# A change to a kernel

A Trainium2 kernel in raw Bass. Each change is traced through the code before it is run; then its result is given, and at the end why.

## The inputs

From the reference program:

~~~python
kernel_name = 'mk_xattn_ffn_d2_seqx_r8_87b434'
~~~

The reference program's inputs, by name, type and shape:

~~~text
x: float32 [32, 64, 512]
ctx_4096: float32 [32, 64, 512]
L0_xattn_Wq: float32 [512, 4096]
L0_xattn_bq: float32 [4096]
L0_xattn_Wkv: float32 [512, 2048]
L0_xattn_bkv: float32 [2048]
L0_xattn_Wo: float32 [4096, 512]
L0_xattn_bo: float32 [512]
L0_ffn_gate_w: float32 [512, 8]
L0_ffn_up_w: float32 [512, 1024]
L0_ffn_down_w: float32 [1024, 512]
L0_ffn_fc1_w: float32 [512, 256]
L0_ffn_fc2_w: float32 [256, 512]
L0_ffn_expert_w: float32 [256, 256]
L0_ffn_ln_gamma: float32 [512]
L0_ffn_ln_beta: float32 [512]
L1_xattn_wq: float32 [512, 512]
L1_xattn_wk: float32 [128, 512]
L1_xattn_wv: float32 [128, 512]
L1_xattn_wo: float32 [512, 512]
L1_xattn_ln_w: float32 [512]
L1_ffn_W_gate: float32 [512, 8]
L1_ffn_b_gate: float32 [8]
L1_ffn_W_e: float32 [8, 512, 512]
L1_ffn_b_e: float32 [8, 512]
~~~

## The kernel

This version passes the check below. Parts that the changes do not touch are left out, as marked.

~~~python
from collections import namedtuple
from contextlib import ExitStack
import concourse.bass as bass
from concourse import mybir
F32 = mybir.dt.float32
F16 = mybir.dt.float16
U32 = mybir.dt.uint32
ACT = mybir.ActivationFunctionType
ALU = mybir.AluOpType
AX = mybir.AxisListType
ds = bass.ds
P = 128
D = 512
KC = D // P
NTOK = 32 * 64
NT = NTOK // P
NC = 4
# ... lines 18 to 30 left out
PS = 64.0
SC0 = UN2 * P ** -0.5
SC1 = UN2 * HD1 ** -0.5
# ... lines 34 to 37 left out
def w(eng, sem, value):
    if not (isinstance(value, int) and value <= 0):
        eng.wait_ge(sem, value)
Place = namedtuple("Place", "qs PT ks qT kT V E PP on onh oT yn b_q b_kv b_tq b_tk b_s b_tp b_pv b_to b_y")
WQ, UP0, UP1, SMALL, DN0, DN1, FC2KV, WO = range(8)
PIECES = (WQ, UP0, UP1, SMALL, DN0, DN1, FC2KV, WO, 8, 9, 12, 13, 10, 11, 14, 15)
def build(nc, x, ctxT, wB, wX, biasB, bo, gam, bet, lnw, be, bg, w_split, out):
    with ExitStack() as stack:
        def sb(name, cols, dt=F16):
            return stack.enter_context(nc.sbuf_tensor(name, [P, cols], dt))[:, :]
        def sem(name):
            return stack.enter_context(nc.semaphore(name))
        banks = [stack.enter_context(nc.psum_tensor(f"bank{i}", [P, 512], F32))[:, :] for i in range(8)]
        banks16 = [b.bitcast(F16) for b in banks]
        X = sb("X", NT * D, F32).rearrange("p (t d) -> p t d", t=NT)
# ... lines 53 to 56 left out
        AW = sb("AW", 10240)
# ... lines 58 to 60 left out
        ident = sb("ident", P)
# ... lines 62 to 68 left out
        smx = sb("smx", 3 * 16, F32)
# ... lines 70 to 95 left out
        PPb = AW[:, 2048:4096].rearrange("p (k s m) -> p k s m", s=2, m=64)
        PTb = AW[:, 4096:6144]
# ... lines 98 to 133 left out
        REST = Place(qs=heads(R4[:, 4096:6144]), PT=R4[:, 4096:6144], ks=kheads(R4[:, 6144:7168]), qT=qturned(R4[:, 7168:9216]),
                     kT=kturned(R4[:, 9216:10240]), V=vhalves(R4[:, 10240:10752]), E=exps(R4[:, 10752:12800].bitcast(F32)),
                     PP=phalves(R2[:, 16384:18432]), on=R4[:, 12800:13312].bitcast(F32), onh=ohalves(R5[:, 0:512]),
                     oT=oturned(R5[:, 512:1024]), yn=yn, b_q=0, b_kv=1, b_tq=(4, 5), b_tk=6, b_s=(0, 1),
                     b_tp=((4, 5), (4, 5)), b_pv=6, b_to=7, b_y=0)
        TILE1 = REST._replace(qT=qturned(R3[:, 3072:4096].bitcast(F16)), kT=kturned(R3[:, 1024:1536].bitcast(F16)),
                              PP=phalves(R3[:, 2048:3072].bitcast(F16)), onh=ohalves(R2[:, 16384:17408].bitcast(F32)),
                              oT=oturned(R2[:, 17408:18432].bitcast(F32)), yn=R3[:, 2560:3072], b_tq=(5, 0), b_tk=1)
        yn2 = R3[:, 1536:2048]
        y_last = R2[:, 15360:16384].bitcast(F32)
        T20 = parts(R1, 0, KC, P)
        TILE0 = Place(qs=heads(R1[:, 1024:3072]), PT=R1[:, 1024:3072], ks=kheads(R1[:, 3072:4096]), qT=qturned(R1[:, 4096:6144]),
                      kT=kturned(R1[:, 6144:7168]), V=vhalves(R1[:, 7168:7680]), E=exps(R3[:, 0:1024]),
# ... lines 147 to 152 stand in the diff
            return REST
        raw_in = [sem("raw_in0"), sem("raw_in1")]
        x_in = [sem(f"x_in{c}") for c in range(NC)]
        const_in, gb_in, out_done = sem("const_in"), sem("gb_in"), sem("out_done")
        be_in = {e: sem(f"be_in{e}") for e in range(0, NE, 2)}
        w_scaled, w_hi, w_lo = sem("w_scaled"), sem("w_hi"), sem("w_lo")
        w0_hi, w0_lo = sem("w0_hi"), sem("w0_lo")
        kv0_in, q0_in, o0_in, ctx0_in, bias_in = (sem(n) for n in ("kv0_in", "q0_in", "o0_in", "ctx0_in", "bias_in"))
        ctx_hi, ctx_lo = sem("ctx_hi"), sem("ctx_lo")
        id_zero, id_ready, bias_ready, bo_added = sem("id_zero"), sem("id_ready"), sem("bias_ready"), sem("bo_added")
        n_bn, n_mv, n_arg, n_ln, n_r0, n_a, n_a2, n_b, n_r = (sem("n_" + s) for s in "bn mv arg ln r0 a a2 b r".split())
        n_xn, n_hi, n_lo, n_turned, n_stored = (sem("n_" + s) for s in "xn hi lo turned stored".split())
# ... lines 165 to 171 stand in the diff
        g_mm, g_top, g_sum = sem("g_mm"), sem("g_top"), sem("g_sum")
        f_mm, f_rt, f_y, f_t, f_g, f_b, f_add = (sem("f_" + s) for s in "mm rt y t g b add".split())
        y_bn, y_mv, y_arg, y_ln, y_r0, y_a, y_a2, y_b, y_r = (sem("y_" + s) for s in "bn mv arg ln r0 a a2 b r".split())
        a_q, a_qhi, a_qlo, a_kv, a_kvhi, a_klo, a_kdup = (sem("a_" + s) for s in "q qhi qlo kv kvhi klo kdup".split())
        q_in, k_in, pr_in = [sem("q_in0"), sem("q_in1")], sem("k_in"), sem("pr_in")
        a_tq, a_tqev, a_tk, a_tkev = (sem("a_" + s) for s in "tq tqev tk tkev".split())
        b_s, b_max, b_sub, b_exp, b_sum, b_rec, b_phi, b_plo = (
            sem("b_" + s) for s in "s max sub exp sum rec phi plo".split())
        b_t, b_tev, b_o, b_on, b_ohi, b_olo = (sem("b_" + s) for s in "t tev o on ohi olo".split())
        a_to, a_toev, a_y, a_add = (sem("a_" + s) for s in "to toev y add".split())
        r_mm, r_lg, r_top, r_idx, r_f, r_m1, r_m2, r_mask = (sem("r_" + s) for s in "mm lg top idx f m1 m2 mask".split())
        e_mm, e_bias, e_rel, e_acc, x_done = (sem(s) for s in "e_mm e_bias e_rel e_acc x_done".split())
        z_ready = sem("z_ready")
        st_out = sem("st_out")
        z0_ready = sem("z0_ready")
        up_in, fc1_in, ex_in, dn_in, fc2_in = (sem(n) for n in ("up_in", "fc1_in", "ex_in", "dn_in", "fc2_in"))
        wq_in, wkv_in, wo_in, g1_in = sem("wq_in"), sem("wkv_in"), sem("wo_in"), sem("g1_in")
        we_in = [sem(f"we_in{e}") for e in range(NE)]
        waits_passed = sem("waits_passed")
# ... lines 191 to 196 left out
        def attn_stat(n):
            return n * 2 + 30 if not isinstance(n, int) or n > 1 else (28, 33)[n]
        def ffn_stat(n):
            return n * 2 + 35 if not isinstance(n, int) or n < NT - 2 else 48 + n
        def attn_turn(n):
            return n * 2 + 31 if not isinstance(n, int) or n > 0 else 28
        def chunk_first(c):
            return c * TC + NT + TC + (1 if c == 2 else 0)
        def tile_root(n):
            return 7 if isinstance(n, int) and n == attn_stat(0) else n - 24
        def chunk_root_of(c):
            return c + 6 if c == 2 else c + 5
        def ffn_turn(n):
            return n * 2 + 34 if not isinstance(n, int) or n < NT - 1 else 63
# ... lines 211 to 215 left out
        def _(sp):
            def x_chunk(c):
                sp.dma_start(X[:, c * TC:(c + 1) * TC, :],
# ... lines 219 to 223 left out
            def kp(k):
                return k[1] if isinstance(k, tuple) else k % 2
# ... lines 226 to 249 left out
            def spare(k, x, conv_before):
                piece(k, wX[ds(x, 1)].rearrange("a p n -> (a p) n") if not isinstance(x, int) else wX[x], conv_before)
            def store(x, conv):
                sp.wait_ge(w_lo, conv + 1)
                dst = w_split[ds(x, 1)].rearrange("a p n -> (a p) n") if not isinstance(x, int) else w_split[x]
# ... lines 255 to 312 left out
            sp.wait_ge(b_s, 4)
# ... lines 314 to 324 left out
            def turn_q(n):
                sp.wait_ge(a_qlo, n + 1)
                sp.wait_ge(b_s, n * 2)
# ... lines 328 to 332 left out
            def turn_p(n, b):
                sp.wait_ge(b_plo, n * 2 + b + 1)
                sp.wait_ge(b_o, n * 2 + b)
                sp.dma_start_transpose(blocks(REST.PT), REST.PP.rearrange("p k s m -> p (k s m)")).then_inc(pr_in, 16)
            def store_out(n):
                sp.wait_ge(x_done, n + 1)
                sp.dma_start(out[n * P:(n + 1) * P, :], X[:, n, :]).then_inc(out_done, 16)
# ... lines 340 to 352 left out
        def _(pool):
            g = nc.gpsimd
            g.memset(ident, 0.0).then_inc(id_zero, 1)
            pool.wait_ge(id_zero, 1)
            g.affine_select(out=ident, in_=ident, compare_op=ALU.not_equal, fill=1.0, base=0,
# ... lines 358 to 360 left out
            def split(conv, src, hi, lo, scale=WS, row_scale=None):
                if row_scale is None:
                    g.tensor_scalar(src, src, scale, 1.0, ALU.mult, ALU.mult).then_inc(w_scaled, 1)
                else:
                    for k in range(KC):
                        last = g.tensor_scalar(src[:, k * D:(k + 1) * D], src[:, k * D:(k + 1) * D],
                                               row_scale[:, k:k + 1], scale, ALU.mult, ALU.mult)
                    last.then_inc(w_scaled, 1)
                alone(pool, w_scaled, conv + 1)
                g.tensor_scalar(hi, src, 1.0, 1.0, ALU.mult, ALU.mult).then_inc(w_hi, 1)
                pool.wait_ge(w_hi, conv + 1)
                rest(src, hi, lo)
            def rest(src, hi, lo):
                for a in range(0, src.shape[1], FINE):
                    q = slice(a, a + FINE)
                    last = g.tensor_tensor(lo[:, q], src[:, q], hi[:, q], ALU.subtract)
# ... lines 377 to 386 left out
            def add_bo(c):
                pool.wait_ge(y_add, (c + 1) * TC)
                for t in range(c * TC, (c + 1) * TC):
                    g.tensor_tensor(X[:, t, :], X[:, t, :], bob, ALU.add).then_inc(bo_added, 1)
# ... lines 391 to 394 left out
            g.tensor_scalar(biases, biases, WS, 1.0, ALU.mult, ALU.mult).then_inc(bias_ready, 1)
# ... lines 396 to 400 left out
            def spare_piece(conv, slot, arrivals, stored, row_scale=None):
                alone(pool, raw_in[slot], arrivals * 16)
                src, hi, lo = raw[:, slot, :], staged[:, 0:2048], staged[:, 2048:4096]
                if row_scale is None:
                    g.tensor_scalar(src, src, WS, 1.0, ALU.mult, ALU.mult).then_inc(w_scaled, 1)
                else:
                    for k in range(KC):
                        last = g.tensor_scalar(src[:, k * D:(k + 1) * D], src[:, k * D:(k + 1) * D],
                                               row_scale[:, k:k + 1], WS, ALU.mult, ALU.mult)
# ... lines 410 to 413 left out
                g.tensor_scalar(hi, src, 1.0, 1.0, ALU.mult, ALU.mult).then_inc(w_hi, 1)
# ... lines 415 to 451 left out
            def add_experts(n):
                for e in range(1, NE):
# ... lines 454 to 456 left out
                    g.tensor_tensor(acc, acc, tmp[:, e % 2, :], ALU.add).then_inc(e_acc, 1)
                pool.wait_ge(e_acc, n * (NE - 1) + NE - 1)
                xt = X[:, ds(n, 1), :].rearrange("p a d -> p (a d)")
                g.tensor_tensor(xt, xt, acc, ALU.add).then_inc(x_done, 1)
# ... lines 461 to 463 left out
        def newton(dve, s, k, n, sem_r0, sem_a, sem_a2, sem_b, sem_r):
            v_, r0, a_, b_, r_ = (s[:, m * k:(m + 1) * k] for m in (0, 2, 3, 4, 5))
            dve.wait_ge(sem_r0, n + 1)
            nc.vector.tensor_tensor(a_, v_, r0, ALU.mult).then_inc(sem_a, 1)
            dve.wait_ge(sem_a, n + 1)
            nc.vector.tensor_tensor(b_, a_, r0, ALU.mult).then_inc(sem_a2, 1)
            dve.wait_ge(sem_a2, n + 1)
            nc.vector.tensor_scalar(a_, b_, -0.5, 1.5, ALU.mult, ALU.add).then_inc(sem_b, 1)
            dve.wait_ge(sem_b, n + 1)
            nc.vector.tensor_tensor(r_, r0, a_, ALU.mult).then_inc(sem_r, 1)
            dve.wait_ge(sem_r, n + 1)
        def root(act, s, k, n, sem_arg, sem_ln, sem_r0):
# ... lines 476 to 478 left out
            nc.scalar.activation(s[:, 2 * k:3 * k], s[:, k:2 * k], ACT.Exp, scale=-0.5).then_inc(sem_r0, 1)
# ... lines 480 to 486 left out
        def chunk_var(dve, c, first=None):
# ... lines 488 to 492 left out
            nc.vector.tensor_scalar(croot[:, 0:TC], cmv[:, :, 1], EPS, None, ALU.add).then_inc(n_arg, 1)
# ... lines 494 to 497 left out
        def chunk_xn(dve, n, t, xt, buf):
            if t >= 2:
                dve.wait_ge(n_lo, n - 1)
            nc.vector.tensor_scalar(buf[:, t % 2, :], xt, cmv[:, t, 0:1], croot[:, 5 * TC + t:5 * TC + t + 1],
                                    ALU.subtract, ALU.mult).then_inc(n_xn, 1)
        def tile_lo(dve, n, par, src, turned=None):
            dve.wait_ge(n_hi, n + 1)
            w(dve, n_turned, n - 1 if turned is None else turned)
            nc.vector.tensor_tensor(xs[:, par, 1, :], src, xs[:, par, 0, :], ALU.subtract).then_inc(n_lo, 1)
        def tile_hi(act, n, par, src, turned=None):
            act.wait_ge(n_xn, n + 1)
            w(act, n_turned, n - 1 if turned is None else turned)
            nc.scalar.activation(xs[:, par, 0, :], src, ACT.Copy).then_inc(n_hi, 1)
        def tile_turn(pe, n, par, bank, stored):
            pe.wait_ge(n_lo, n + 1)
            w(pe, n_stored, stored)
            for sk in range(2 * KC):
                last = pe.transpose(banks16[bank][:, sk * P:(sk + 1) * P],
                                    xs[:, par, sk // KC, (sk % KC) * P:(sk % KC + 1) * P], ident)
            last.then_inc(n_turned, 1)
        def tile_store(act, n, bank, dst):
            act.wait_ge(n_turned, n + 1)
            nc.scalar.activation(dst, banks16[bank][:, 0:2 * KC * P].rearrange("p (a n) -> p a n", a=2 * KC),
                                 ACT.Copy).then_inc(n_stored, 1)
        def norm_stats(dve, n, par, xt, rms=False):
# ... lines 523 to 527 left out
            nc.vector.tensor_scalar(s[:, 8:9], s[:, 7:8], 1.0 + EPS if rms else 1.0, EPS * EPS if rms else EPS,
                                    ALU.mult, ALU.add).then_inc(n_arg, 1)
        def norm_root(act, n, par):
            root(act, stat[:, 16 * par + 8:16 * par + 14], 1, tile_root(n), n_arg, n_ln, n_r0)
        def norm_apply(dve, n, par, xt, buf):
            s = stat[:, 16 * par:16 * par + 16]
            newton(dve, s[:, 8:14], 1, tile_root(n), n_r0, n_a, n_a2, n_b, n_r)
            nc.vector.tensor_scalar(buf, xt, s[:, 6:7], s[:, 13:14], ALU.subtract, ALU.mult).then_inc(n_xn, 1)
        def n_is_first(n):
            return isinstance(n, int) and n == 0
        def has(n, back):
            return not isinstance(n, int) or 0 <= n - back < NT
        def x_tile(n):
            return X[:, n, :] if isinstance(n, int) else X[:, ds(n, 1), :].rearrange("p a d -> p (a d)")
        @block.tensor
        def _(pe):
# ... lines 544 to 556 left out
            def b_proj(s, c, par, j, place=None):
                n = s * 6 + (j if place is None else place)
                w(pe, p_lo, n - 1)
                if isinstance(s, int) and 0 < s < NC and j == 4:
                    pe.wait_ge(ctx_lo, s + 1)
                if j < 5:
                    W_ = WBq[par] if j < 4 else WBkv[par]
                    src = XT if j < 4 else CT
                    cols = slice(j * P, (j + 1) * P) if j < 4 else slice(0, P)
# ... lines 566 to 569 left out
                        last = group3(banks[1][:, t * P:(t + 1) * P],
                                      [(lambda p, k=k: CT[:, c, p, k, t * P:(t + 1) * P],
                                        lambda p, k=k: WBkv[par][:, p, k, P:2 * P]) for k in range(KC)], None)
                    last.then_inc(p_mm, 1)
            def b_scores(s, hf):
                for blk in range(8):
                    b, hp = 4 * hf + blk // 2, blk % 2
                    last = group3(banks[2 + hf][:, blk * 64:(blk + 1) * 64],
# ... lines 578 to 591 stand in the diff
                    pe.wait_ge(o_lo, s * 4 + jb - 1)
                elif not (isinstance(s, int) and s == 0):
                    pe.wait_ge(y_add, s * 4 + jb - 1)
                out_v = banks[6 + jb % 2].rearrange("p (h b l) -> p h b l", h=HG, b=2)
                for bb in range(2):
                    b = 2 * jb + bb
                    for p in range(2):
                        last = pe.matmul(out_v[:, :, bb, :], V[:, b, p, :],
                                         PTb[:, b * 256:(b + 1) * 256], start=(p == 0), stop=(p == 1))
                last.then_inc(o_mm, 1)
            def b_out(s, par, t):
                pe.wait_ge(o_lo, s * 4 + (3 if t == 0 else 4))
                if isinstance(s, int) and s == 0 and t == 0:
# ... lines 605 to 615 left out
            def ffn_job(c, q):
# ... lines 617 to 619 left out
                if isinstance(c, int) and c == 0 and kind != UP:
# ... lines 621 to 631 left out
            def b_step(s, c, par, last, norm=None, split=None):
                def turn(t):
                    if norm is not None:
                        tile_turn(pe, norm + t, t % 2, 2 + t % 2, norm + t - 1)
                pe.wait_ge(p_lo, 6 if isinstance(s, int) and s == 0 else s * 6 + 5)
                b_scores(s, 0)
                b_scores(s, 1)
                early = isinstance(s, int) and s < 2
                def out(t):
                    if not (isinstance(s, int) and s <= 2):
                        b_out(s - 1, par if c > 0 else 1 - par, t)
# ... lines 643 to 650 stand in the diff
                    turn(1)
                    b_pv(s, 2)
                    b_pv(s, 3)
                    b_out(s, par, 0)
                    b_out(s, par, 1)
                    turn(2)
                    turn(3)
                    b_out(s, par, 2)
# ... lines 659 to 661 left out
                def proj(j):
                    b_proj(s + 1, (c + 1) % NC, par if c < NC - 1 else 1 - par, j)
                if split is not None:
                    pe.wait_ge(w_lo, split)
                out(0)
                out(1)
                proj(0)
                out(2)
# ... lines 670 to 677 stand in the diff
                proj(4)
                b_pv(s, 2)
                b_pv(s, 3)
                proj(5)
                if early:
                    for t in range(TC):
                        b_out(s, par, t)
                        if t % 2 == 0:
                            turn(t)
                            turn(t + 1)
# ... lines 688 to 691 left out
            for place, j in enumerate(FIRST):
# ... lines 693 to 712 left out
            def ffn_down(c, t):
                if t >= 2:
                    pe.wait_ge(f_y, c * TC + t - 1)
                tt = slice(t * P, (t + 1) * P)
                if t == 0 and isinstance(c, int):
# ... lines 718 to 723 left out
            def ffn_fc2(t):
                tt = slice(t * P, (t + 1) * P)
                group3(banks[7 if t % 2 == 0 else 3], [(lambda p, k=k: eoT[:, p, k, tt], lambda p, k=k: Wfc2[:, p, k, :])
                                                       for k in range(2)], f_mm)
            def ffn_chunk(c):
# ... lines 729 to 739 left out
                for t in range(TC):
                    if ahead and t == 1:
                        pe.wait_ge(a_qlo, 1)
# ... lines 743 to 747 left out
                    ffn_fc2(t)
                    if ahead and t == 2:
                        pe.wait_ge(n_stored, n + 3)
                        turn_k(0)
                    if t < 2:
                        for u in (2 * t, 2 * t + 1):
                            tile_turn(pe, n + u, u % 2, 4 + u % 2, n + (u - 1))
                pe.wait_ge(n_stored, n + TC)
# ... lines 756 to 761 stand in the diff
            def turn_q(n):
                pe.wait_ge(a_qlo, n + 1)
                pl = home(n)
                for t in range(16):
                    bank, k = pl.b_tq[t // 8], t % 8
                    last = pe.transpose(banks16[bank][:, k * P:(k + 1) * P],
                                        pl.qs[:, 2 * t:2 * t + 2].rearrange("p h s d -> p (h s d)"), ident)
                last.then_inc(a_tq, 1)
            def turn_k(n):
                pe.wait_ge(a_kdup, n + 1)
                for g in range(NG):
                    last = pe.transpose(banks16[home(n).b_tk][:, g * P:(g + 1) * P], home(n).ks[:, g].rearrange("p j s d -> p (j s d)"), ident)
                last.then_inc(a_tk, 1)
            def scores(n, b):
                if b == 0:
                    w(pe, a_add, n)
                    pe.wait_ge(a_kvhi, n + 1)
                    pe.wait_ge(a_klo, n + 1)
                    if n < 2:
                        pe.wait_ge(a_tqev, n + 1)
# ... lines 782 to 796 stand in the diff
            def turn_p(n, b):
                pe.wait_ge(b_plo, n * 2 + b + 1)
                if b == 1:
                    pe.wait_ge(b_tev, n * 2 + 1)
                for blk in range(16):
                    last = pe.transpose(banks16[home(n).b_tp[b][blk // 8]][:, (blk % 8) * P:(blk % 8 + 1) * P],
                                        home(n).PP[:, blk].rearrange("p s m -> p (s m)"), ident)
                last.then_inc(b_t, 1)
            def weigh_v(n, b):
                if n < 2:
                    pe.wait_ge(b_tev, n * 2 + b + 1)
# ... lines 808 to 811 left out
                pl = home(n)
                for blk in range(16):
                    g = blk % NG
                    for p in range(2):
                        last = pe.matmul(banks[pl.b_pv][:, blk * 16:(blk + 1) * 16], pl.PT[:, blk * P:(blk + 1) * P],
                                         pl.V[:, b, p, g * 16:(g + 1) * 16], start=(p == 0), stop=(p == 1))
                last.then_inc(b_o, 1)
            def turn_o(n):
                pe.wait_ge(b_olo, n * 2 + 2)
                for b in range(2):
                    for p in range(2):
                        for q in range(2):
                            k = b * 4 + p * 2 + q
                            last = pe.transpose(banks16[home(n).b_to][:, k * P:(k + 1) * P], home(n).onh[:, b, p, q * P:(q + 1) * P], ident)
# ... lines 826 to 831 stand in the diff
                pe.wait_ge(n_stored, ffn_turn(n) + 1)
                group3(banks[7][:, 0:NE], [(lambda p, k=k: tt[:, p, k, :], lambda p, k=k: Wg1[:, p, k, :])
                                           for k in range(KC)], r_mm)
            def expert(n, e, tt):
                if isinstance(n, int) and n == 0:
                    pe.wait_ge(we_in[e], 16)
                    pe.wait_ge(f_y, NT)
                if not (isinstance(n, int) and n == 0 and e < 2):
# ... lines 840 to 945 left out
        def _(act):
            sc = nc.scalar
# ... lines 948 to 950 left out
            def w0_part(dst, src):
                sc.activation(dst, src, ACT.Copy, scale=WS).then_inc(w0_hi, 1)
# ... lines 953 to 955 left out
            sc.activation(CT[:, 0, 0].rearrange("p k n -> p (k n)"), raw[:, 1, :], ACT.Copy).then_inc(ctx_hi, 1)
            chunk_root(act, 0)
            def bias_col(g, a):
                return biases[:, ds(g + a, 1)] if not isinstance(g, int) else biases[:, g + a:g + a + 1]
            def proj_hi(s, g, j, place=None):
                alone(act, p_mm, s * 6 + (j if place is None else place) + 1)
                if j < 4:
                    sc.activation(qT[:, 0, :, j, :], banks[j % 2].rearrange("p (b l) -> p b l", l=64), ACT.Identity, bias=bias_col(g * HG, j)).then_inc(p_hi, 1)
                elif j == 4:
                    sc.activation(kT[:, 0, :], banks[0], ACT.Identity, bias=bias_col(g, 32)).then_inc(p_hi, 1)
                else:
                    v = banks[1].rearrange("p (t d) -> p t d", t=TC)
                    for odd in range(2):
                        for half in range(2):
                            last = sc.activation(V[64 * half:64 * half + 64, odd:BC:2, 0, :],
                                                 v[64 * odd:64 * odd + 64], ACT.Copy, scale=UN)
                    last.then_inc(p_hi, 1)
            def o_part(s, g, jb):
                alone(act, o_mm, s * 4 + jb + 1)
                sc.activation(oT[:, 0, :, jb * P:(jb + 1) * P], banks[6 + jb % 2].rearrange("p (h n) -> p h n", h=HG), ACT.Identity,
                              bias=bias_col(g, 40)).then_inc(o_hi, 1)
            def b_step(s, g, gn, last, norm=None):
# ... lines 978 to 983 left out
                def turned_x(t):
                    if norm is not None and norm < NT:
                        x_turned(norm + t, t)
                    elif norm is not None:
                        tile_store(act, norm + t, 2 + t % 2, T1[:, :, :, t * P:(t + 1) * P].rearrange("p s k n -> p (s k) n"))
                def exp(hf):
                    act.wait_ge(s_sub, s * 2 + hf + 1)
                    e = Eb[:, 8 * hf:8 * hf + 8, :]
# ... lines 992 to 1009 stand in the diff
                    o_part(s, g, 1)
                    turned_x(0)
                    turned_x(1)
                    o_part(s, g, 2)
                    o_part(s, g, 3)
                    hi(2)
                    hi(3)
                    turned_x(2)
                    turned_x(3)
                    return
                early = isinstance(s, int) and s < NC - 1
                exp(0)
                exp(1)
                if early:
                    proj(0)
                phi(0)
# ... lines 1026 to 1039 stand in the diff
                o_part(s, g, 0)
                o_part(s, g, 1)
                hi(0)
                proj(4)
                hi(1)
                o_part(s, g, 2)
                o_part(s, g, 3)
                proj(5)
# ... lines 1048 to 1053 left out
            def q0_half(h):
                cols = slice(256 * h, 256 * h + 256)
# ... lines 1056 to 1095 left out
            def job(c, q):
                kind, m = JOBS[q]
                act.wait_ge(u_mm, c * 12 + q + 1)
                if kind == UP:
                    sc.activation(rel[:, m % 2, :], banks[q % 2], ACT.Relu, scale=UN).then_inc(u_rel, 1)
                    act.wait_ge(u_sq, c * 8 + m + 1)
                    sc.activation(hT[:, 0, m, :], h32, ACT.Copy).then_inc(u_hi, 1)
                else:
                    dst = (xlT if kind == FC1 else eoT)[:, 0, m, :]
                    sc.activation(dst, banks[q % 2], ACT.Copy, scale=UN).then_inc(u_hi, 1)
# ... lines 1106 to 1141 left out
            def expert(n, e):
# ... lines 1143 to 1147 left out
                sc.activation(dst, tmp[:, e % 2, :], ACT.Relu, scale=msk[:, 16 + e:17 + e]).then_inc(e_rel, 1)
            def project_hi(n):
                pl = home(n)
                act.wait_ge(a_q, n + 1)
                q = banks[pl.b_q].rearrange("p (h d) -> p h d", h=32)
                sc.activation(pl.qs[:, :, 0, :], q, ACT.Copy)
                sc.activation(pl.qs[:, :, 2, :], q, ACT.Copy).then_inc(a_qhi, 1)
                act.wait_ge(a_kv, n + 1)
                k = banks[pl.b_kv][:, 0:P].rearrange("p (g d) -> p g d", g=NG)
                sc.activation(pl.ks[:, :, 0, 0, :], k, ACT.Copy)
                sc.activation(pl.ks[:, :, 0, 1, :], k, ACT.Copy)
                for b in range(2):
                    for half in range(2):
                        last = sc.activation(pl.V[64 * half:64 * half + 64, b, 0, :],
                                             banks[pl.b_kv][64 * b:64 * b + 64, P:2 * P], ACT.Copy, scale=UN)
                last.then_inc(a_kvhi, 1)
            def turned_q(n):
                pl = home(n)
                act.wait_ge(a_tq, n + 1)
                for h in range(2):
                    last = sc.activation(pl.qT[:, :, 8 * h:8 * h + 8, :].rearrange("p b t l -> p t b l"),
                                         banks16[pl.b_tq[h]].rearrange("p (t b l) -> p t b l", t=8, b=2), ACT.Copy)
                last.then_inc(a_tqev, 1)
            def turned_k(n):
                act.wait_ge(a_tk, n + 1)
# ... lines 1173 to 1185 stand in the diff
                    act.wait_ge(b_o, n * 2 + 1)
                for h in range(2):
                    last = sc.activation(home(n).PT[:, h * 1024:(h + 1) * 1024], banks16[home(n).b_tp[b][h]], ACT.Copy)
                last.then_inc(b_tev, 1)
            def out_hi(n, b):
                act.wait_ge(b_on, n * 2 + b + 1)
                sc.activation(home(n).onh[:, b, 0, :], home(n).on, ACT.Copy).then_inc(b_ohi, 1)
            def turned_o(n):
                act.wait_ge(a_to, n + 1)
                for b in range(2):
                    last = sc.activation(home(n).oT[:, :, :, b * 64:(b + 1) * 64],
                                         banks16[home(n).b_to][:, b * 512:(b + 1) * 512].rearrange("p (s u l) -> p s u l", s=4, u=2),
                                         ACT.Copy)
# ... lines 1199 to 1291 left out
        def _(dve):
# ... lines 1293 to 1297 left out
            def w0_rest(n, dst, src, hi):
                dve.wait_ge(w0_hi, n)
                v.scalar_tensor_tensor(out=dst, in0=src, scalar=WS, in1=hi, op0=ALU.mult, op1=ALU.subtract).then_inc(w0_lo, 1)
            w0_rest(1, WBkv[0][:, 1].rearrange("p k n -> p (k n)"), raw_kv0, WBkv[0][:, 0].rearrange("p k n -> p (k n)"))
            dve.wait_ge(ctx_hi, 1)
            v.tensor_tensor(CT[:, 0, 1].rearrange("p k n -> p (k n)"), raw[:, 1, :],
                            CT[:, 0, 0].rearrange("p k n -> p (k n)"), ALU.subtract).then_inc(ctx_lo, 1)
            def q0_rest(h):
                cols = slice(256 * h, 256 * h + 256)
# ... lines 1307 to 1320 left out
            def bias_col(g, a):
                return biases[:, ds(g + a, 1)] if not isinstance(g, int) else biases[:, g + a:g + a + 1]
            def lo(dst, src, bias, hi, done):
                v.scalar_tensor_tensor(out=dst, in0=src, scalar=bias, in1=hi, op0=ALU.add, op1=ALU.subtract).then_inc(done, 1)
            def proj_lo(s, g, j, place=None):
# ... lines 1326 to 1328 left out
                elif j == 4:
                    lo(kT[:, 1, :], banks[0], bias_col(g, 32), kT[:, 0, :], p_lo)
                else:
                    vv = banks[1].rearrange("p (t d) -> p t d", t=TC)
                    for odd in range(2):
                        h = slice(64 * odd, 64 * odd + 64)
                        last = v.scalar_tensor_tensor(out=V[0:64, odd:BC:2, 1, :], in0=vv[h], scalar=UN,
                                                      in1=V[h, odd:BC:2, 0, :], op0=ALU.mult, op1=ALU.subtract)
                    last.then_inc(p_lo, 1)
            def b_step(s, c, g, gn, last, norm=None, first_again=False):
                first = None if norm is None else norm % NT
                def stats():
                    if isinstance(s, int) and s == NG * NC - 2:
                        chunk_stats(dve, NC, x_tile)
                    elif norm is not None:
# ... lines 1344 to 1355 left out
                def blocks(hf):
                    return slice(8 * hf, 8 * hf + 8)
                def wide(cols):
                    return cols.unsqueeze(2).to_broadcast([P, 8, 64])
                def shift(hf):
                    n = s * 2 + hf + 1
                    S = banks[2 + hf].rearrange("p (k m) -> p k m", m=64)
                    dve.wait_ge(s_mm, n)
                    v.tensor_reduce(smx[:, blocks(hf)], S, AX.X, ALU.max).then_inc(s_max, 1)
                    dve.wait_ge(s_max, n)
                    v.tensor_tensor(Eb[:, blocks(hf), :], S, wide(smx[:, blocks(hf)]), ALU.subtract).then_inc(s_sub, 1)
                def prob(hf):
                    n = s * 2 + hf + 1
                    sums, recs = smx[:, 16 + 8 * hf:24 + 8 * hf], smx[:, 32 + 8 * hf:40 + 8 * hf]
                    dve.wait_ge(s_exp, n)
                    v.tensor_reduce(sums, Eb[:, blocks(hf), :], AX.X, ALU.add).then_inc(s_sum, 1)
# ... lines 1372 to 1374 left out
                    v.scalar_tensor_tensor(out=Eb[:, blocks(hf), :], in0=Eb[:, blocks(hf), :], scalar=PS,
                                           in1=wide(recs), op0=ALU.mult, op1=ALU.mult).then_inc(s_prob, 1)
                def plo(hf):
                    dve.wait_ge(s_phi, s * 2 + hf + 1)
                    v.tensor_tensor(PPb[:, blocks(hf), 1, :], Eb[:, blocks(hf), :], PPb[:, blocks(hf), 0, :],
                                    ALU.subtract).then_inc(s_plo, 1)
                def olo(jb):
                    dve.wait_ge(o_hi, s * 4 + jb + 1)
                    cols = slice(jb * P, (jb + 1) * P)
                    lo(oT[:, 1, :, cols], banks[6 + jb % 2].rearrange("p (h n) -> p h n", h=HG), bias_col(g, 40),
                       oT[:, 0, :, cols], o_lo)
                def add(s, c, t):
                    dve.wait_ge(y_mm, s * 4 + t + 1)
                    if t == 0 and not isinstance(s, int) and not first_again:
                        dve.wait_ge(bo_added, (c + 1) * TC)
                    xt = x_tile(c * TC + t)
                    v.scalar_tensor_tensor(out=xt, in0=banks[6 + t % 2], scalar=UN2, in1=xt,
                                           op0=ALU.mult, op1=ALU.add).then_inc(y_add, 1)
                if last:
                    shift(0)
                    add(s - 1, c - 1, 0)
                    shift(1)
                    prob(0)
                    add(s - 1, c - 1, 1)
# ... lines 1399 to 1401 left out
                    add(s - 1, c - 1, 2)
                    add(s - 1, c - 1, 3)
# ... lines 1404 to 1415 left out
                    add(s, c, 0)
                    xlo(2)
                    xlo(3)
                    for t in range(1, TC):
                        add(s, c, t)
                    return
                early = isinstance(s, int) and s < 2
                def add_last(t):
                    if not (isinstance(s, int) and s <= 2):
                        add(s - 1, (c - 1) % NC, t)
# ... lines 1426 to 1428 left out
                if isinstance(s, int) and s < NC - 1:
# ... lines 1430 to 1436 left out
                if not (isinstance(s, int) and s < NC - 1):
# ... lines 1438 to 1440 left out
                if isinstance(s, int) and s < NC - 1:
                    proj(1)
                    dve.wait_ge(ctx_hi, s + 2)
                    v.tensor_tensor(CT[:, s + 1, 1].rearrange("p k n -> p (k n)"), raw[:, s % 2, :],
                                    CT[:, s + 1, 0].rearrange("p k n -> p (k n)"), ALU.subtract).then_inc(ctx_lo, 1)
                stats()
                if not (isinstance(s, int) and s < NC - 1):
# ... lines 1448 to 1462 left out
                if early:
                    xnorm(2)
                    add(s, c, 0)
                    xlo(2)
                    add(s, c, 1)
                    xnorm(3)
                    xlo(3)
                    add(s, c, 2)
                    add(s, c, 3)
# ... lines 1472 to 1501 left out
            def y_tile(n):
                return y_last if isinstance(n, int) and n == NT - 1 else yn
            def y_stats(n):
# ... lines 1505 to 1509 left out
                v.tensor_scalar(ystat[:, 8:9], ystat[:, 7:8], EPS, None, ALU.add).then_inc(y_arg, 1)
            def y_norm(n):
                newton(dve, ystat[:, 8:14], 1, n, y_r0, y_a, y_a2, y_b, y_r)
                y = y_tile(n)
                v.tensor_scalar(y, y, ystat[:, 6:7], ystat[:, 13:14], ALU.subtract, ALU.mult).then_inc(f_t, 1)
                dve.wait_ge(f_t, n + 1)
                v.tensor_tensor(y, y, gamb, ALU.mult).then_inc(f_g, 1)
            def y_add_to_x(n):
                y = y_tile(n)
                dve.wait_ge(f_g, n + 1)
                v.tensor_tensor(y, y, betb, ALU.add).then_inc(f_b, 1)
                dve.wait_ge(f_b, n + 1)
                v.tensor_tensor(x_tile(n), x_tile(n), y, ALU.add).then_inc(f_add, 1)
            def job(c, q):
# ... lines 1524 to 1526 left out
                if kind == UP:
                    dve.wait_ge(u_rel, c * 8 + m + 1)
                    w(dve, u_lo, c * 12 + q)
                    v.tensor_tensor(h32, rel[:, m % 2, :], rel[:, m % 2, :], ALU.mult).then_inc(u_sq, 1)
                    dve.wait_ge(u_hi, c * 12 + q + 1)
                    v.tensor_tensor(hT[:, 1, m, :], h32, hT[:, 0, m, :], ALU.subtract).then_inc(u_lo, 1)
                else:
                    dst = xlT if kind == FC1 else eoT
                    dve.wait_ge(u_hi, c * 12 + q + 1)
                    v.scalar_tensor_tensor(out=dst[:, 1, m, :], in0=banks[q % 2], scalar=UN,
                                           in1=dst[:, 0, m, :], op0=ALU.mult, op1=ALU.subtract).then_inc(u_lo, 1)
            def gate_sums(c):
# ... lines 1539 to 1543 left out
                for t in range(TC):
                    mm = v.tensor_scalar(rsum[:, t:t + 1], m8[:, t * NE:t * NE + 1],
                                         m8[:, t * NE + 1:t * NE + 2], UN2, ALU.add, ALU.mult)
                mm.then_inc(g_sum, 1)
            def y_of(c, t):
# ... lines 1549 to 1554 left out
                v.tensor_scalar(part, banks[bf], rsum[:, t:t + 1], None, ALU.mult).then_inc(f_rt, 1)
                dve.wait_ge(f_rt, n + 1)
                v.scalar_tensor_tensor(out=y_tile(n), in0=banks[bd], scalar=UN, in1=part, op0=ALU.mult, op1=ALU.add).then_inc(f_y, 1)
# ... lines 1558 to 1601 left out
            def mask_of(n):
                dve.wait_ge(r_mm, n + 1)
                v.scalar_tensor_tensor(out=lgt, in0=banks[7][:, 0:NE], scalar=UN, in1=bgb,
                                       op0=ALU.mult, op1=ALU.add).then_inc(r_lg, 1)
# ... lines 1606 to 1612 left out
                v.tensor_scalar(msk[:, 0:8], iota8, idxf[:, 0:1], 0.5, ALU.is_equal, ALU.mult).then_inc(r_m1, 1)
                v.tensor_scalar(msk[:, 8:16], iota8, idxf[:, 1:2], 0.5, ALU.is_equal, ALU.mult).then_inc(r_m2, 1)
# ... lines 1615 to 1617 left out
                v.tensor_tensor(msk[:, 16:24], msk[:, 0:8], msk[:, 8:16], ALU.add).then_inc(r_mask, 1)
            def expert(n, e):
                if isinstance(n, int) and n == 0 and e in (0, 2, 4):
# ... lines 1621 to 1626 left out
                elif e > 2:
# ... lines 1628 to 1630 left out
                v.scalar_tensor_tensor(out=tmp[:, e % 2, :], in0=banks[2 + e % 2], scalar=UN, in1=beb[:, e, :],
                                       op0=ALU.mult, op1=ALU.add).then_inc(e_bias, 1)
            def q_lo(n):
                pl = home(n)
                dve.wait_ge(a_qhi, n + 1)
                v.tensor_tensor(pl.qs[:, :, 1, :], banks[pl.b_q].rearrange("p (h d) -> p h d", h=32), pl.qs[:, :, 0, :],
                                ALU.subtract).then_inc(a_qlo, 1)
            def kv_lo(n):
                pl = home(n)
                ks, V = pl.ks, pl.V
                dve.wait_ge(a_kvhi, n + 1)
                v.tensor_tensor(ks[:, :, 0, 2, :], banks[pl.b_kv][:, 0:P].rearrange("p (g d) -> p g d", g=NG),
                                ks[:, :, 0, 0, :], ALU.subtract)
                for b in range(2):
                    h = slice(64 * b, 64 * b + 64)
                    last = v.scalar_tensor_tensor(out=V[0:64, b, 1, :], in0=banks[pl.b_kv][h, P:2 * P], scalar=UN,
                                                  in1=V[h, b, 0, :], op0=ALU.mult, op1=ALU.subtract)
                last.then_inc(a_klo, 1)
                alone(dve, a_klo, n + 1)
                v.tensor_copy(ks[:, :, 1, 0:3, :], ks[:, :, 0, 0:3, :]).then_inc(a_kdup, 1)
# ... lines 1651 to 1677 stand in the diff
                dve.wait_ge(b_rec, n * 2 + b + 1)
                v.tensor_tensor(pl.on.rearrange("p (k d) -> p k d", d=16), banks[pl.b_pv][:, 0:256].rearrange("p (k d) -> p k d", d=16),
                                wide(smx[:, 32:48], 16), ALU.mult).then_inc(b_on, 1)
            def out_lo(n, b):
                pl = home(n)
                dve.wait_ge(b_ohi, n * 2 + b + 1)
                v.tensor_tensor(pl.onh[:, b, 1, :], pl.on, pl.onh[:, b, 0, :], ALU.subtract).then_inc(b_olo, 1)
            def add_out(n):
                dve.wait_ge(a_y, n + 1)
                xt = x_tile(n)
                v.scalar_tensor_tensor(out=xt, in0=banks[home(n).b_y], scalar=UN2, in1=xt, op0=ALU.mult, op1=ALU.add).then_inc(a_add, 1)
# ... lines 1689 to 1855 left out
~~~

## The check

Each version is built for the chip and then run in the instruction-level simulator with its race detector on. The run must end, and the outputs must be finite and agree with the reference within bounds. A version can fail by a data race, a semaphore race, a deadlock, NaN or inf, wrong values, a read of memory that it has not written, or a refusal by the build. The simulator fills memory that was never written with NaN and refuses most reads of bytes that still belong to an earlier tile. The race detector takes semaphore waits and drains, with what follows from them, as order. Queue order serves between TensorE's matmuls and transposes, except in the row-tile case below; on another engine it does not order a compute instruction's write after an earlier compute instruction's read, whatever the distance. It also counts as data races, when nothing orders them, two engines on one PSUM bank and 32-partition quadrant, reads included; two matmuls from different row tiles of one tiling mode into one bank and quadrant; and two Pool instructions in which different Q7 cores both read or both write the same 16 partitions, the cores being counted from each operand's start partition. A wait on an engine's compute instruction covers its earlier compute instructions. Most reads of SBUF or PSUM bytes last written under another tensor's name are refused, padding included.

## Change 1, to the kernel above

~~~diff
--- before.py
+++ after.py
@@ -147,6 +147,14 @@
                       PP=phalves(R3[:, 1024:2048].bitcast(F16)), on=R1[:, 7680:8192].bitcast(F32),
                       onh=ohalves(R3[:, 2048:2560]), oT=oturned(R3[:, 0:512]), yn=R1[:, 7168:8192].bitcast(F32),
                       b_q=2, b_kv=3, b_tq=(0, 1), b_tk=4, b_s=(2, 3), b_tp=((6, 7), (6, 7)), b_pv=4, b_to=5, b_y=4)
+        def early(n):
+            return isinstance(n, int) and n < 2
+        def s_banks(n, b):
+            return home(n).b_s if early(n) or b == 0 else (4, 5)
+        def s_parts(n, b):
+            if early(n):
+                return [home(n).E[:, 8 * h:8 * h + 8, :] for h in range(2)]
+            return [banks[i].rearrange("p (k m) -> p k m", m=64) for i in s_banks(n, b)]
         def home(n):
             if isinstance(n, int) and n < 2:
                 return (TILE0, TILE1)[n]
@@ -165,7 +173,7 @@
         p_mm, p_hi, p_lo = sem("p_mm"), sem("p_hi"), sem("p_lo")
         s_mm, s_max, s_sub, s_exp, s_sum, s_rec, s_prob, s_phi, s_plo = (
             sem("s_" + s) for s in "mm max sub exp sum rec prob phi plo".split())
-        t_mm, t_ev = sem("t_mm"), sem("t_ev")
+        t_in = [sem("t_in0"), sem("t_in1")]
         o_mm, o_hi, o_lo = sem("o_mm"), sem("o_hi"), sem("o_lo")
         y_mm, y_add = sem("y_mm"), sem("y_add")
         u_mm, u_rel, u_sq, u_hi, u_lo = (sem("u_" + s) for s in "mm rel sq hi lo".split())
@@ -578,14 +586,8 @@
                                   [(lambda p: qT[:, p, b, 2 * hp:2 * hp + 2, :].rearrange("p h l -> p (h l)"),
                                     lambda p: kT[:, p, b * 64:(b + 1) * 64])], None)
                 last.then_inc(s_mm, 1)
-            def b_turn(s, hf):
-                pe.wait_ge(s_plo, s * 2 + hf + 1)
-                for blk in range(8):
-                    last = pe.transpose(banks16[4 + hf][:, blk * P:(blk + 1) * P],
-                                        PPb[:, 8 * hf + blk].rearrange("p s m -> p (s m)"), ident)
-                last.then_inc(t_mm, 1)
             def b_pv(s, jb):
-                pe.wait_ge(t_ev, s * 2 + jb // 2 + 1)
+                pe.wait_ge(t_in[jb // 2], (s + 1) * 16)
                 if jb == 0:
                     pe.wait_ge(p_lo, s * 6 + 6)
                 if jb >= 2:
@@ -643,8 +645,6 @@
                 if last:
                     for t in range(TC):
                         out(t)
-                    b_turn(s, 0)
-                    b_turn(s, 1)
                     b_pv(s, 0)
                     b_pv(s, 1)
                     turn(0)
@@ -670,8 +670,6 @@
                 out(3)
                 proj(1)
                 proj(2)
-                b_turn(s, 0)
-                b_turn(s, 1)
                 proj(3)
                 b_pv(s, 0)
                 b_pv(s, 1)
@@ -756,6 +754,8 @@
             def project(n, ctx_t, tt):
                 pl = home(n)
                 pe.wait_ge(n_stored, attn_turn(n) + 1)
+                if n >= 3:
+                    pe.wait_ge(b_plo, n * 2 - 1)
                 group3(banks[pl.b_q], [(lambda p, k=k: tt[:, p, k, :], lambda p, k=k: Wq1[:, p, k, :]) for k in range(KC)], a_q)
                 group3(banks[pl.b_kv][:, 0:256], [(lambda p, k=k: ctx_t(p, k), lambda p, k=k: Wkv1[:, p, k, :])
                                                   for k in range(KC)], a_kv)
@@ -782,15 +782,18 @@
                         pe.wait_ge(a_tkev, n + 1)
                     else:
                         pe.wait_ge(k_in, (n - 1) * 16)
+                elif n < 2:
+                    pe.wait_ge(b_sub, n * 2 + 1)
                 else:
-                    pe.wait_ge(b_sub, n * 2 + 1)
+                    pe.wait_ge(b_plo, n * 2)
+                    pe.wait_ge(b_tev, 4)
                 if n >= 2:
                     pe.wait_ge(q_in[b], (n - 1) * 16)
                 pl = home(n)
                 for blk in range(16):
                     j, g = blk % 2, blk // 2
                     rows = slice(64 * j, 64 * j + 48)
-                    last = pe.matmul(banks[pl.b_s[j]][:, g * 64:(g + 1) * 64],
+                    last = pe.matmul(banks[s_banks(n, b)[j]][:, g * 64:(g + 1) * 64],
                                      pl.qT[rows, b, 2 * g:2 * g + 2, :].rearrange("p t l -> p (t l)"),
                                      pl.kT[rows, g, b * 64:(b + 1) * 64], start=True, stop=True)
                 last.then_inc(b_s, 1)
@@ -826,6 +829,8 @@
                 last.then_inc(a_to, 1)
             def output(n):
                 pe.wait_ge(a_toev, n + 1)
+                if 2 <= n < NT - 1:
+                    pe.wait_ge(a_qlo, n + 2)
                 group3(banks[home(n).b_y], [(lambda p, qu=qu: home(n).oT[:, 2 * p + qu // 2, qu % 2, :], lambda p, qu=qu: Wo1[:, p, qu, :])
                                   for qu in range(4)], a_y)
             def gate(n, tt):
@@ -992,18 +997,21 @@
                     sc.activation(e, e, ACT.Exp, scale=SC0).then_inc(s_exp, 1)
                 def phi(hf):
                     act.wait_ge(s_prob, s * 2 + hf + 1)
+                    w(act, t_in[hf], s * 16)
                     sc.activation(PPb[:, 8 * hf:8 * hf + 8, 0, :], Eb[:, 8 * hf:8 * hf + 8, :], ACT.Copy).then_inc(s_phi, 1)
-                def turned(hf):
-                    act.wait_ge(t_mm, s * 2 + hf + 1)
-                    sc.activation(PTb[:, hf * 1024:(hf + 1) * 1024], banks16[4 + hf], ACT.Copy).then_inc(t_ev, 1)
+                def turn(hf):
+                    act.wait_ge(s_plo, s * 2 + hf + 1)
+                    w(act, o_mm, s * 4 - 2 + 2 * hf)
+                    act.dma_start_transpose(PTb[:, hf * 1024:(hf + 1) * 1024].rearrange("p (k n) -> p k n", n=P),
+                                            PPb[:, 8 * hf:8 * hf + 8].rearrange("p k s m -> p (k s m)")).then_inc(t_in[hf], 16)
                 if last:
                     chunk_root(act, norm // TC)
                     exp(0)
                     exp(1)
                     phi(0)
                     phi(1)
-                    turned(0)
-                    turned(1)
+                    turn(0)
+                    turn(1)
                     hi(0)
                     hi(1)
                     o_part(s, g, 0)
@@ -1026,14 +1034,16 @@
                 phi(1)
                 if early:
                     proj(1)
+                    turn(0)
+                    turn(1)
                     act.wait_ge(raw_in[s % 2], (32, 16, 48)[s])
                     sc.activation(CT[:, s + 1, 0].rearrange("p k n -> p (k n)"), raw[:, s % 2, :], ACT.Copy).then_inc(ctx_hi, 1)
                 else:
                     proj(0)
+                    turn(0)
+                    turn(1)
                     proj(1)
                 proj(2)
-                turned(0)
-                turned(1)
                 if norm is not None:
                     chunk_root(act, norm // TC)
                 proj(3)
@@ -1173,13 +1183,16 @@
                 sc.activation(home(n).kT, banks16[home(n).b_tk].rearrange("p (t n) -> p t n", t=8), ACT.Copy).then_inc(a_tkev, 1)
             def exponentials(n, b):
                 m = n * 2 + b + 1
-                E = home(n).E
                 act.wait_ge(b_sub, m)
-                sc.activation(E, E, ACT.Exp, scale=SC1).then_inc(b_exp, 1)
+                for S in s_parts(n, b):
+                    last = sc.activation(S, S, ACT.Exp, scale=SC1)
+                last.then_inc(b_exp, 1)
                 act.wait_ge(b_exp, m)
                 if n >= 2:
                     w(act, pr_in, (m - 5) * 16)
-                sc.activation(home(n).PP[:, :, 0, :], E, ACT.Copy, scale=PS).then_inc(b_phi, 1)
+                for h, S in enumerate(s_parts(n, b)):
+                    last = sc.activation(home(n).PP[:, 8 * h:8 * h + 8, 0, :], S, ACT.Copy, scale=PS)
+                last.then_inc(b_phi, 1)
             def turned_p(n, b):
                 act.wait_ge(b_t, n * 2 + b + 1)
                 if b == 1:
@@ -1651,27 +1664,31 @@
             def wide(cols, k):
                 return cols.unsqueeze(2).to_broadcast([P, cols.shape[1], k])
             def less_max(n, b):
-                pl = home(n)
                 dve.wait_ge(b_s, n * 2 + b + 1)
+                S = [banks[i].rearrange("p (k m) -> p k m", m=64) for i in s_banks(n, b)]
                 for h in range(2):
-                    last = v.tensor_reduce(smx[:, 8 * h:8 * h + 8], banks[pl.b_s[h]].rearrange("p (k m) -> p k m", m=64), AX.X, ALU.max)
+                    last = v.tensor_reduce(smx[:, 8 * h:8 * h + 8], S[h], AX.X, ALU.max)
                 last.then_inc(b_max, 1)
                 dve.wait_ge(b_max, n * 2 + b + 1)
-                for h in range(2):
-                    last = v.tensor_tensor(pl.E[:, 8 * h:8 * h + 8, :], banks[pl.b_s[h]].rearrange("p (k m) -> p k m", m=64),
-                                           wide(smx[:, 8 * h:8 * h + 8], 64), ALU.subtract)
+                for h, E in enumerate(s_parts(n, b)):
+                    last = v.tensor_tensor(E, S[h], wide(smx[:, 8 * h:8 * h + 8], 64), ALU.subtract)
                 last.then_inc(b_sub, 1)
             def row_sums(n, b):
                 dve.wait_ge(b_exp, n * 2 + b + 1)
-                v.tensor_reduce(smx[:, 16:32], home(n).E, AX.X, ALU.add).then_inc(b_sum, 1)
+                for h, E in enumerate(s_parts(n, b)):
+                    last = v.tensor_reduce(smx[:, 16 + 8 * h:24 + 8 * h], E, AX.X, ALU.add)
+                last.then_inc(b_sum, 1)
             def reciprocals(n, b):
                 dve.wait_ge(b_sum, n * 2 + b + 1)
                 v.reciprocal(smx[:, 32:48], smx[:, 16:32]).then_inc(b_rec, 1)
             def probs_lo(n, b):
                 PP = home(n).PP
                 dve.wait_ge(b_phi, n * 2 + b + 1)
-                v.scalar_tensor_tensor(out=PP[:, :, 1, :], in0=home(n).E, scalar=PS, in1=PP[:, :, 0, :],
-                                       op0=ALU.mult, op1=ALU.subtract).then_inc(b_plo, 1)
+                for h, E in enumerate(s_parts(n, b)):
+                    k = slice(8 * h, 8 * h + 8)
+                    last = v.scalar_tensor_tensor(out=PP[:, k, 1, :], in0=E, scalar=PS, in1=PP[:, k, 0, :],
+                                                  op0=ALU.mult, op1=ALU.subtract)
+                last.then_inc(b_plo, 1)
             def out_scale(n, b):
                 pl = home(n)
                 dve.wait_ge(b_o, n * 2 + b + 1)
~~~

### Trace

1. The hunks, in order.
- New `early`, `s_banks`, `s_parts`: for tiles n >= 2, scores of b=0 use banks (0,1) and scores of b=1 use banks (4,5). The working copy E is now the PSUM banks themselves.
- `t_mm`, `t_ev` become `t_in[0..1]`.
- `b_turn` is removed from PE, and `b_pv` waits `t_in[jb//2] >= (s+1)*16`.
- `project` gains `b_plo >= 2n-1` for n >= 3.
- `scores` with b=1, n >= 2: `b_sub` is replaced by `b_plo >= 2n` and `b_tev >= 4`.
- `output` gains `a_qlo >= n+2`.
- ACT: `phi` waits `t_in[hf] >= s*16`; `turned` becomes `turn`, a DMA transpose PPb -> PTb. The turns move earlier in `b_step`.
- ACT `exponentials` works on two 8-block parts.
- DVE `less_max`, `row_sums` and `probs_lo` work on two parts each.

2. Transpose shape. The source `PPb[:, 8*hf:8*hf+8]` flattens to 1024 contiguous fp16 columns. The destination is `PTb[:, hf*1024:(hf+1)*1024]` as [128, 8, 128]. Block k transposed gives partition (s m), column = query row, the layout of the old `banks16[4+hf]` copy. Dtype is 2-byte, destination is SBUF, and the issuer is ACT, which the Trainium skill's DMA page allows for a plain transpose. The operand is legal.

3. Does the DMA read finished data? `turn` waits `s_plo >= 2s+hf+1`. DVE's `plo` waited `s_phi`, so both halves of PPb have landed. For PPb reuse, `phi` at s=1 waits `t_in[hf] >= 16`, so the transpose of s=0 is complete; `plo` follows through `s_phi`. At s=0 the wait is skipped by `w` and no transpose has been issued. Ordered.

4. PTb reuse. `turn(0)` at s waits `o_mm >= 4s-2`, which is `b_pv(s-1,1)`; `turn(1)` waits `4s`, which is `b_pv(s-1,3)`. At s=1 these are 2 and 4. At s=0 they are -2 and 0, skipped. `b_pv(s,jb)` needs 16(s+1). Can a later transpose raise `t_in[0]` while PE still waits for step s? No: `turn(0)` at s+1 needs `o_mm >= 4s+2`, past both of PE's waits on `t_in[0]`. For hf=1 the value 4s+4 does the same. No mixed completions on one semaphore.

5. Waits removed with `b_turn`: PE's `s_plo` wait also protected banks 2 and 3 against later `tile_turn` or `b_scores`. The wait on `t_in` now carries it, since ACT issued the DMA after `s_plo`, and `s_plo` follows `s_sub`. That protection survives.

6. Do ACT and SP transposes overlap in flight? The SP turns printed for REST wait `a_qlo` or `b_plo` of second-attention tiles, while ACT's belong to the first attention, whose results PE has waited for by `t_in`. The streams are separated by that data chain.

7. Could moving `turn` ahead of `ctx_hi` or `proj(1)` on ACT close a cycle? DVE waits `ctx_hi >= s+2` in its early branch; a cycle through it needs `plo` after that wait. The DVE calls of `plo` are in left-out lines, so this cannot be decided and nothing printed shows a cycle.

8. Second attention, banks at n=2. `scores(2,0)` writes banks 0 and 1 after `a_kvhi`, `a_klo >= 3` and `q_in[0] >= 16`. `scores(2,1)` writes 4 and 5 after `b_plo >= 4` and `b_tev >= 4`, so tile 1's transposes in `b_tp` (4,5) are evacuated. At n=8, b=1, `b_plo >= 16` is the end of `probs_lo(7,1)`. The two row tiles (rows 0 and 64) write different banks through index j. No row-tile clash. The steady `tile_turn` bank is left out and stays open.

9. `if n >= 3` and `2 <= n < NT - 1` need integers. `scores` already branches on `n < 2`, and `store_out` indexes `X[:, n, :]`. Plain integers fit those lines.

10. The new PSUM operands. `less_max(2,0)` reduces and subtracts in place in banks 0 and 1, 4-byte writes, each instruction with one PSUM tensor input. `exponentials` waits `b_sub >= 5`, runs Exp in place in banks 0 and 1, then increments `b_exp` to 5. The dtypes and port counts are legal.

11. What runs after `b_exp` = 5? ACT passes its own `act.wait_ge(b_exp, m)` and issues `sc.activation(home(n).PP[:, 8 * h:8 * h + 8, 0, :], S, ACT.Copy, scale=PS)`, reading bank 0 then bank 1, incrementing `b_phi` only at the end. DVE's `row_sums(2,0)` has the single line `dve.wait_ge(b_exp, n * 2 + b + 1)` and then `tensor_reduce` over bank 0 and bank 1. Both engines are released by the same increment onto the same banks, all four quadrants. Before the change E was SBUF, where two readers are harmless. The PSUM page of the Trainium skill says ScalarE-read with VectorE-read on one bank and quadrant is a collision, and the check counts it.

12. Could the DVE call order prevent that? It is left out. If `row_sums` precedes `probs_lo`, as in definition order and as `prob` precedes `plo` in the first attention, nothing in it waits `b_phi` and the pair is unordered. If `probs_lo` comes first, its `b_phi` wait covers ACT's Copy. But then the new guard in `project(3)`, `b_plo >= 5`, covers only `probs_lo(2,0)`, not a later `row_sums(2,0)` still reading banks 0 and 1. Only another wait in unseen PE lines or through `n_stored` would save that ordering.

13. For b=1 the same pair meets in banks 4 and 5 after `b_exp` = 6. Reuse of 4 and 5 is later guarded by `a_add` of the tile in the next `scores(n,0)`, so only the read-read pair matters there. Tiles 0 and 1 keep SBUF E and are unaffected.

14. `output(n)` waits `a_qlo >= n+2`: bank 0 holds the next tile's q until DVE's `q_lo(n+1)` has read it. This needs `project(n+1)` earlier on PE and `q_lo(n+1)` ahead of `add_out(n)` on DVE; those call orders are left out.

15. Weighing. The first-attention DMA path is closed by `t_in`, `o_mm` and `s_plo`. The strongest fault is the move of E to PSUM while `row_sums` keeps only its `b_exp` wait beside ACT's Copy, from tile 2 onward. A wait cycle from the moved turns is possible but unsupported by printed lines. The forecast is a data race on a PSUM bank, with the unseen DVE call order as the remaining doubt.

Verdict before the run: it fails with a data race (chance of passing: 30 in 100).

### Result

The version failed with a data race.

~~~text
PsumBankConflict: PSUM bank conflict (core 0): DVE READ(bank0) and the earlier Activation READ(bank0) both use PSUM bank 0, partitions 0-31, and nothing orders them: the earlier instruction is Activation instruction #900 and engine DVE is only synchronized with Activation instructions through #899.
Prior Instruction I-17261 : ACT Activation wait:S[b_exp]>=5 out=[dt.float16@R2_set+16384:[[21504, 128], [128, 8], [1, 64]]] in=[dt.float32@bank0_set:[[512, 128], [1, 512]], 0, 64, 0] func=ActivationFunctionType.Copy 
Current Instruction I-20814 : DVE TensorReduce wait:S[b_exp]>=R[DVE_tmp_20772] out=[dt.float32@smx_set+16:[[48, 128], [1, 8]]] in=[dt.float32@bank0_set:[[512, 128], [64, 8], [1, 64]]] op=AluOpType.add axis=AxisListType.X 
~~~

## Trying a fix

Step 11 found it: Activation #900, waiting `b_exp` >= 5, is the Copy in `exponentials(2, 0)` reading bank 0; DVE's TensorReduce is `row_sums`, ordered only through #899. For PSUM-resident tiles `row_sums` must wait for that Copy's `b_phi`, covering banks 4 and 5 too.

~~~diff
--- before.py
+++ after.py
@@ -1675,5 +1675,5 @@
                 last.then_inc(b_sub, 1)
             def row_sums(n, b):
-                dve.wait_ge(b_exp, n * 2 + b + 1)
+                dve.wait_ge(b_exp if early(n) else b_phi, n * 2 + b + 1)
                 for h, E in enumerate(s_parts(n, b)):
                     last = v.tensor_reduce(smx[:, 16 + 8 * h:24 + 8 * h], E, AX.X, ALU.add)
~~~

`b_phi` comes after both Copies, so every `row_sums` read follows them, and it covers the earlier Exp. By the waits in SP's `turn_p`, ACT's `pr_in` wait needs earlier `probs_lo` and `b_o`, so a cycle is unlikely. The failed wait shows `probs_lo(2, 0)` had not yet passed `b_phi`, so its `b_plo` likely covers `row_sums`. Left-out PE order around banks 0, 1, 4 and 5 may still hide a second race. Chance of passing: 72 in 100.

The patched version passed the check.

The run confirms that waiting for `b_phi` from tile 2 on closes the reported pair and that no wait cycle or second race shows; the patched version was not run on a chip. It cures the fault. It gives up the overlap of the row sums with ACT's Copies, while tiles 0 and 1 keep theirs. The `row_sums` line serves both values of `b`, so no other place needs mending. The forecast's doubt about PE order rested on left-out lines.

## Why change 1 failed

The rule comes from the message and from the Trainium skill's page "PSUM — Partial Sum Buffer": two engines may not access one bank and quadrant at once, reads included. Before the change `E` for tiles from 2 on was `REST.E` in SBUF, where two readers do not collide, so one increment could release both. The fault is real on a chip as well, where the two reads overlap in time: that page measures ScalarE-read with VectorE-read raising `PSUM_COLLISION`, mostly with wrong data.

The trace in hindsight. The forecast was right, by the real cause, which step 11 found. The deciding steps 11 and 13 hold, and so do the recounts: `project(3)` waits for 5, `scores(2,1)` for `b_plo` 4, and `turn` for 4s-2 and 4s.

Step 12's doubt about DVE call order is settled by the message: no `b_phi` wait covering that Copy stood before the reduction. The patched version's pass settles, as far as the check goes, the possible cycle of step 7, the open `tile_turn` bank of step 8 and the call order of step 14. Steps 7, 8, 12 and 14 rested on left-out lines. Step 6 separated the transpose streams with some of the issuing order unseen, and a simulator pass proves nothing about that on a chip.

To carry over. When a working buffer moves from SBUF into a PSUM bank, list every pair of engines that touch the same bank and quadrant, readers with readers too, and check that completion waits, direct or through other engines, order each pair. One increment that releases two engines onto the same bank and quadrant, with nothing else to order them, leaves them open to a collision.
